# A change to a kernel

A Trainium2 kernel in raw Bass. Each change is traced through the code before it is run; then its result is given, and at the end why.

## The inputs

The reference program's inputs, by name, type and shape:

~~~text
x: float32 [16, 56, 256]
ctx_1024: float32 [16, 1500, 128]
mask_BxS2_bf1: bool [16, 1500]
L0_xattn_Wq: float32 [256, 2048]
L0_xattn_Wk: float32 [128, 1024]
L0_xattn_Wv: float32 [128, 1024]
L0_xattn_Wo: float32 [2048, 256]
L0_ffn_factors: float32 [8, 256, 256]
L0_ffn_bias: float32 [256]
L1_xattn_Wq: float32 [256, 2048]
L1_xattn_Wk: float32 [128, 2048]
L1_xattn_Wv: float32 [128, 2048]
L1_xattn_Wo: float32 [2048, 256]
L1_xattn_gq: float32 [128]
L1_xattn_gk: float32 [128]
L1_ffn_w_router: float32 [256, 16]
L1_ffn_we1: float32 [16, 256, 128]
L1_ffn_we3: float32 [16, 256, 128]
L1_ffn_we2: float32 [16, 128, 256]
L1_ffn_ws1: float32 [256, 512]
L1_ffn_ws3: float32 [256, 512]
L1_ffn_ws2: float32 [512, 256]
~~~

## The kernel

This version passes the check below. Parts that the changes do not touch are left out, as marked.

~~~python
import collections
import itertools
from collections import namedtuple
from contextlib import ExitStack
import concourse.bass as bass
from concourse import mybir
F32 = mybir.dt.float32
F32R = mybir.dt.float32r
BF16 = mybir.dt.bfloat16
U8 = mybir.dt.uint8
ALU = mybir.AluOpType
ACT = mybir.ActivationFunctionType
AX = mybir.AxisListType
B, QS, D = 16, 56, 256
S, C = 1500, 128
H, HD, G0 = 16, 128, 8
KT, NT = 125, 12
QW, HALF = H * QS, H * QS // 2
TT, NTT = 112, 8
KC = D // 128
RANK, E, HS = 8, 16, 512
NEXP = E + HS // 128
TOPK = 4
LN_EPS = 1e-5
# ... lines 25 to 30 left out
NPROD, NPROD_ACT, LAG_N, NLOW = 5, 2, 3, 4
# ... lines 32 to 34 left out
JOBS, STEP_JOBS = [], {}
def plan():
    made = collections.Counter()
    def add(kind, b):
        JOBS.append(Job(kind, b, made[kind, b]))
        made[kind, b] += 1
        return len(JOBS) - 1
    STEP_JOBS[-1, 0] = [add(kind, 0) for kind in "M" * (2 * NT) + "TT"]
# ... lines 43 to 51 stand in the diff
    return JOBS.index(Job(kind, b, i))
def first_of(b, kind):
    return job_at(kind, b, 0)
def last_of(b, kinds):
    return max(n for t in range(NT) for n in STEP_JOBS.get((b, t), []) if JOBS[n].kind in kinds) if b >= 0 else 2 * NT - 1
ORDER = [("S", 0, 0), ("S", 0, 1), ("S", 1, 0), ("S", 1, 1), ("D", 0, 0), ("E", 0, 0), ("E", 0, 1)]
ORDER += [("S", t, half) for t in range(2, NT) for half in range(2)]
assert len(ORDER) % 3 == 0
def need(eng, sem, value):
    if isinstance(value, int) and value <= 0:
        return
    eng.wait_ge(sem, value)
def layer_norm_vector(dve, m, s):
    for j in range(NTT):
        dve.bn_stats(m.stats[:, j, :], m.x[:, j, :]).then_inc(s.ln_stats, 1)
    dve.wait_ge(s.ln_stats, NTT)
    for j in range(NTT):
        dve.bn_aggr(m.meanvar[:, j, :], m.stats[:, j, :]).then_inc(s.ln_aggr, 1)
    dve.wait_ge(s.ln_aggr, NTT)
    dve.tensor_scalar(m.vareps[:, :], m.meanvar[:, :, 1], LN_EPS, None, ALU.add).then_inc(s.ln_var, 1)
    dve.wait_ge(s.ln_std, 1)
    dve.reciprocal(m.rstd[:, :], m.std[:, :]).then_inc(s.ln_rstd, 1)
    dve.wait_ge(s.ln_rstd, 1)
    for j in range(NTT):
        dve.tensor_scalar(m.xn[:, j, :], m.x[:, j, :], m.meanvar[:, j, 0:1], m.rstd[:, j:j + 1],
                          ALU.subtract, ALU.mult).then_inc(s.xn, 1)
def layer_norm_scalar(act, m, s):
    act.wait_ge(s.ln_var, 1)
    act.activation(m.std[:, :], m.vareps[:, :], ACT.Sqrt).then_inc(s.ln_std, 1)
LN_SEMAPHORES = ["ln_stats", "ln_aggr", "ln_var", "ln_std", "ln_rstd", "xn"]
def semaphores(sem, tag, names):
    return namedtuple("Semaphores", names)(*[sem(f"{tag}_{n}") for n in names])
class Buffers:
    pass
class Banks:
    def __init__(self, jobs, sems, count=8):
        self.jobs, self.sems, self.count = jobs, sems, count
    def number(self, n):
        return sum(j[0] == self.jobs[n][0] for j in self.jobs[:n + 1])
    def wait_free(self, pe, n):
        if n >= self.count:
            pe.wait_ge(self.sems[self.jobs[n - self.count][0]], self.number(n - self.count))
def before_attention(nc, m, a, tag, sem):
    s = semaphores(sem, tag, LN_SEMAPHORES + ["ld_x", "ld_mask", "ld_const", "ld_w0", "ld_w1", "const", "ready", "on_act", "on_dve", "xnT",
                 "fold", "g_hi", "mcount"])
    jobs = [("act", "fold", i) for i in range(8)]
# ... lines 98 to 101 left out
    banks = Banks(jobs, {"act": s.on_act, "dve": s.on_dve})
    with ExitStack() as ctx:
        sb = lambda n, sh, dt: ctx.enter_context(nc.sbuf_tensor(f"{tag}_{n}", sh, dt))
        bk = [ctx.enter_context(nc.psum_tensor(f"{tag}_bk{i}", [128, 512], F32)) for i in range(8)]
# ... lines 106 to 112 left out
        block = ctx.enter_context(nc.Block())
        @block.sync
        def _(sp):
            sp.dma_start(wqT[:, :, :], a.wqT0).then_inc(s.ld_w0, 16)
            sp.dma_start(wkT0[:, :, :], a.wkT0).then_inc(s.ld_w0, 16)
            sp.dma_start(m.x[:, :, :], a.x).then_inc(s.ld_x, 16)
            sp.dma_start(wkT1[:, :, :], a.wkT1).then_inc(s.ld_w1, 16)
            sp.dma_start(masku[:, :, :], a.mask_cols).then_inc(s.ld_mask, 16)
            sp.dma_start(m.ident[:, :], a.ident).then_inc(s.ld_const, 16)
            sp.dma_start(m.row_of[:, :], a.row_of).then_inc(s.ld_const, 16)
        @block.scalar
        def _(act):
            layer_norm_scalar(act, m, s)
            for n, (who, kind, i) in enumerate(jobs):
                bank = bk[n % 8]
                if kind == "fold":
                    act.wait_ge(s.ready, n + 1)
                    act.activation(fold[:, 2 * i:2 * i + 2, :, :], bank[:, :], ACT.Copy, scale=SCALE).then_inc(s.on_act, 1)
                elif kind == "gram":
                    act.wait_ge(s.ready, n + 1)
                    act.activation(m.norm_hi[:, 512 * i:512 * i + 512], bank[:, :], ACT.Copy).then_inc(s.g_hi, 1)
                elif kind == "turn":
                    act.wait_ge(s.ready, n + 1)
                    act.activation(m.xnT[:, i // 2, HALF * (i % 2):HALF * (i % 2) + HALF], bank[:, 0:HALF],
                                   ACT.Copy).then_inc(s.on_act, 1)
                elif who == "act":
                    act.wait_ge(s.ready, n + 1)
                    h, half = i // 2, i % 2
                    act.activation(m.qs[:, 8 * half:8 * half + 8, h, :],
                                   bank[:, 0:HALF].rearrange("p (b q) -> p b q", q=QS), ACT.Copy).then_inc(s.on_act, 1)
        @block.vector
        def _(dve):
# ... lines 145 to 155 left out
            for n, (who, kind, i) in enumerate(jobs):
# ... lines 157 to 160 left out
                if kind == "gram":
                    dve.wait_ge(s.g_hi, i + 1)
                    cols = slice(512 * i, 512 * i + 512)
# ... lines 164 to 172 left out
        def _(pe):
            for n, (who, kind, i) in enumerate(jobs):
                bank = bk[n % 8]
                banks.wait_free(pe, n)
                if kind == "fold":
                    if i == 0:
                        pe.wait_ge(s.ld_w0, 32)
                    for c in range(4):
                        h, kc = 2 * i + c // 2, c % 2
# ... lines 182 to 194 left out
                elif kind == "turn":
                    if i == 0:
                        pe.wait_ge(s.ld_const, 32)
                        pe.wait_ge(s.xn, NTT)
# ... lines 199 to 202 left out
                else:
                    if i == 0:
                        pe.wait_ge(s.on_act, 12)
# ... lines 206 to 209 left out
                last.then_inc(s.ready, 1)
def batches(eng, body):
    for b in range(B):
        body(b, b % 2, b + 1 < B, b + 2 < B)
def tile_ahead(lag, b, t):
    if t + lag < NT:
        return [(b, t + lag)]
    return [(b + 1, t + lag - NT)] if b + 1 < B else []
def first_attention(nc, m, a, tag, sem):
# ... lines 219 to 233 stand in the diff
        P = [sb(f"probs{i}", [KT, QW], F32) for i in range(NP)]
        acc = sb("acc", [KT, QW], F32)
        top = sb("top", [KT, QW], F32)
        negmax = sb("negmax", [TT, QBLK], F32)
        shift = [sb(f"shift{i}", [TT, QW], F32R) for i in range(2)]
        prod = [sb(f"prod{i}", [KT, 4, C], F32) for i in range(NPROD)]
        prod_act = [sb(f"prod_act{i}", [KT, 4, C], F32) for i in range(NPROD_ACT)]
        msq = sb("msq", [KT, NT, H], F32)
        side = [psum(f"side{i}", [128, 512]) for i in range(3)]
        slots = psum("slots", [128, 3, 512])
        psO = psum("psO", [128, 2, 512])
        block = ctx.enter_context(nc.Block())
        def bank_of(kind, t, half):
            return slots[:, ORDER.index((kind, t, half)) % 3, :]
        def wait_bank(pe, b, kind, t, half):
            at = ORDER.index((kind, t, half)) - 3
            while True:
# ... lines 251 to 254 left out
                kind, t, half = ORDER[at]
                if kind == "S" and b < B:
                    return pe.wait_ge(s.probs, 2 * (NT * b + t) + half + 1)
                if kind == "D" and b > 0:
                    return pe.wait_ge(s.inv, b)
                if kind == "E" and b > 0:
# ... lines 261 to 267 stand in the diff
                need(sp, s.ctx_lo, NLOW * b)
                sp.dma_start(land[:, :], a.ctxT[:, b, :]).then_inc(s.ld_land, 16)
            def load_nat(b):
                need(sp, s.pv, NT * (b - 1))
                need(sp, s.xq, b - 1)
                sp.dma_start(nat[b % 2][:, :, :], a.ctxN[b, :, :, :]).then_inc((s.ld_nat0, s.ld_nat1)[b % 2], 16)
            load_land(0)
            load_nat(0)
            load_land(1)
            for b in range(1, B):
# ... lines 278 to 283 stand in the diff
                act.wait_ge(s.ld_land, 16 * (b + 1))
                if b >= 2:
                    act.wait_ge(s.scores, 2 * NT * (b - 1))
                    act.wait_ge(s.side_pe, last_of(b - 2, "NA") + 1)
                act.activation(chi[b % 2][:, :], land[:, :], ACT.Copy).then_inc(s.ctx_hi, 1)
                act.activation(qhi[b % 2][:, :], m.qs[:, b, :, :].rearrange("p h q -> p (h q)"), ACT.Copy).then_inc(s.q_hi, 1)
            def nat_high(b):
                act.wait_ge((s.ld_nat0, s.ld_nat1)[b % 2], 16 * (b // 2) + 16)
                if b > 0:
                    act.wait_ge(s.side_dve, number(last_of(b - 1, "NA"), "MTNA"))
                act.activation(xq[:, :, :], nat[b % 2][:, :, :], ACT.Copy).then_inc(s.nat_hi, 1)
            def add_up(n):
                b, t, at = JOBS[n].b, JOBS[n].i, number(n, "A") - 1
                act.wait_ge(s.side_dve, number(n, "MTNA"))
# ... lines 298 to 302 left out
                last.then_inc(s.sum_act, 1)
            def norms_out(b):
                act.wait_ge(s.sum_dve, NBLK * (b + 1))
                act.wait_ge(s.sum_act, NT * (b + 1))
                act.activation(m.rk[:, b, :, :], msq[:, :, :], ACT.Copy, bias=RMS_EPS, scale=1.0 / HD).then_inc(s.rk_pre, 1)
            def exp(b, t):
# ... lines 309 to 313 left out
                for i in range(2):
                    act.wait_ge(s.scores, 2 * (NT * b + t) + i + 1)
                    act.activation(P[t % NP][:, HALF * i:HALF * i + HALF], bank_of("S", t, i)[0:KT, 0:HALF], ACT.Exp,
                                   bias=m.mask_bias[:, b, t:t + 1]).then_inc(s.probs, 1)
            def values_out(b):
                act.wait_ge(s.pv, NT * b + NT)
                dst = m.qs[:, b, :, :].rearrange("p (a h) q -> p a (h q)", a=2)
                act.activation(dst, psO[:, :, 0:HALF], ACT.Copy, scale=m.valid[:, b:b + 1]).then_inc(s.o_raw, 1)
# ... lines 322 to 325 left out
            for b in range(B):
                for t in range(NT):
                    if t == NT - 1 and b + 2 < B:
                        high_parts(b + 2)
                    for tile in tile_ahead(1, b, t):
                        exp(*tile)
# ... lines 332 to 337 stand in the diff
                    nat_high(b + 1)
        @block.gpsimd
        def _(pool):
            def context_low(b, i):
                pool.wait_ge(s.ctx_hi, b + 1)
                cols = slice(S // NLOW * i, S // NLOW * (i + 1))
                pool.tensor_tensor(clo[b % 2][:, cols], land[:, cols], chi[b % 2][:, cols].bitcast(F32),
                                   ALU.subtract).then_inc(s.ctx_lo, 1)
            def query_low(b):
# ... lines 347 to 349 left out
                pool.tensor_tensor(qlo[b % 2][:, :], m.qs[:, b, :, :].rearrange("p h q -> p (h q)"),
                                   qhi[b % 2][:, :].bitcast(F32), ALU.subtract).then_inc(s.q_lo, 1)
            def add(b, t):
                pool.wait_ge(s.probs, 2 * (NT * b + t + 1))
                if t == 1:
                    need(pool, s.den, b)
                    pool.tensor_tensor(acc[:, :], P[0][:, :], P[1][:, :], ALU.add).then_inc(s.acc, 1)
                else:
                    pool.wait_ge(s.acc, (NT - 1) * b + t - 1)
                    pool.tensor_tensor(acc[:, :], acc[:, :], P[t % NP][:, :], ALU.add).then_inc(s.acc, 1)
            def halve(n):
                buf = prod[(number(n, "N") - 1) % NPROD]
                pool.wait_ge(s.side_dve, number(n, "MTNA"))
                pool.tensor_tensor(buf[:, :, 0:C // 2], buf[:, :, 0:C // 2], buf[:, :, C // 2:C], ALU.add).then_inc(s.half_sum, 1)
# ... lines 364 to 379 left out
        def _(dve):
            def keep_max(n):
                b, t, half = JOBS[n].b, JOBS[n].i // 2, JOBS[n].i % 2
                cols = slice(HALF * half, HALF * half + HALF)
                bank = side[n % 3][0:KT, 0:HALF]
                bias = m.mask_bias[:, b, t:t + 1]
# ... lines 386 to 441 left out
            def invert(b):
                dve.wait_ge(s.den, b + 1)
                dve.reciprocal(m.inv[0:QBLK, :], bank_of("D", 0, 0)[0:QBLK, 0:TT]).then_inc(s.inv, 1)
# ... lines 445 to 473 left out
        def _(pe):
            def scores_half(b, t, half):
# ... lines 476 to 481 left out
                cols = slice(HALF * half, HALF * half + HALF)
# ... lines 483 to 486 left out
                pe.matmul(out, m.ones_r[:, :], shift[b % 2][:, cols], start=False, stop=True).then_inc(s.scores, 1)
            def values_half(b, t, half):
# ... lines 489 to 493 left out
                cols = slice(HALF * half, HALF * half + HALF)
                last = pe.matmul(psO[:, half, 0:HALF], nat[b % 2][:, t, :], P[t % NP][:, cols], start=t == 0, stop=t == NT - 1)
                if half == 1:
                    last.then_inc(s.pv, 1)
            def sums(b):
                pe.wait_ge(s.acc, (NT - 1) * (b + 1))
                wait_bank(pe, b + 1, "D", 0, 0)
# ... lines 501 to 514 left out
            def side_job(n):
# ... lines 516 to 519 left out
                if kind == "M":
# ... lines 521 to 523 left out
                        pe.wait_ge(s.q_hi, b + 1)
                    last = pe.matmul(bank[0:KT, 0:HALF], chi[b % 2][:, KT * t:KT * t + KT],
                                     qhi[b % 2][:, HALF * half:HALF * half + HALF], start=True, stop=True)
                elif kind == "T":
                    if i == 0:
                        side_done(pe, last_of(b - 1, "M"))
# ... lines 530 to 535 stand in the diff
                    pe.matmul(bank[0:KT, :], chi[b % 2][:, keys], m.norm_lo[:, cols], start=True, stop=False)
                    last = pe.matmul(bank[0:KT, :], chi[b % 2][:, keys], m.norm_hi[:, cols], start=False, stop=True)
                last.then_inc(s.side_pe, 1)
            for n in STEP_JOBS[-1, 0]:
                side_job(n)
            for half in range(2):
# ... lines 542 to 563 left out
def second_attention(nc, m, a, tag, sem):
    s = semaphores(sem, tag, [
# ... lines 566 to 568 left out
    with ExitStack() as ctx:
        sb = lambda n, sh, dt: ctx.enter_context(nc.sbuf_tensor(f"{tag}_{n}", sh, dt))
        psum = lambda n, sh: ctx.enter_context(nc.psum_tensor(f"{tag}_{n}", sh, F32))
        land = sb("land", [C, S], F32)
        chi = [sb(f"chi{i}", [C, S], F32R) for i in range(2)]
        clo = [sb(f"clo{i}", [C, S], F32R) for i in range(2)]
        nat = [sb(f"nat{i}", [KT, NT, C], F32) for i in range(2)]
# ... lines 576 to 584 left out
        block = ctx.enter_context(nc.Block())
        @block.sync
        def _(sp):
            def load_land(b):
                need(sp, s.ctx_lo, b)
                sp.dma_start(land[:, :], a.ctxT[:, bass.ds(b, 1), :]).then_inc(s.ld_land, 16)
            def load_nat(b, par):
                need(sp, s.pv, NT * (b - 1))
                sp.dma_start(nat[par][:, :, :], a.ctxN[bass.ds(b, 1), :, :, :]).then_inc((s.ld_nat0, s.ld_nat1)[par], 16)
            def body(b, par, nxt, nxt2):
                if nxt:
                    load_nat(b + 1, 1 - par)
                if nxt2:
                    load_land(b + 2)
            load_land(0)
            load_nat(0, 0)
            load_land(1)
            batches(sp, body)
        @block.scalar
        def _(act):
# ... lines 605 to 636 left out
        def _(pool):
# ... lines 638 to 640 left out
            def add(b, par, t):
                pool.wait_ge(s.probs, NT * b + t + 1)
                if t == 1:
                    need(pool, s.den, b)
                    pool.tensor_tensor(acc[:, :], P[0][:, :], P[1][:, :], ALU.add).then_inc(s.acc, 1)
                else:
                    pool.wait_ge(s.acc, (NT - 1) * b + t - 1)
                    pool.tensor_tensor(acc[:, :], acc[:, :], P[t % NP][:, :], ALU.add).then_inc(s.acc, 1)
# ... lines 649 to 657 left out
        def _(dve):
            def scale_scores(b, par, t):
# ... lines 660 to 662 left out
                rk = m.rk[:, bass.ds(b, 1), t, :].rearrange("p o (a h) -> p (o a) h", a=2).unsqueeze(3)
# ... lines 664 to 669 left out
            def invert(b):
                dve.wait_ge(s.den, b + 1)
                need(dve, s.o_done, 2 * b)
                for half in range(2):
                    dve.reciprocal(inv[:, half, :], norm_banks[:, half, 0:HALF]).then_inc(s.inv, 1)
# ... lines 675 to 698 left out
        def _(pe):
            def scores_half(b, par, t, half):
                if half == 0:
                    if t == 0:
                        pe.wait_ge(s.ctx_lo, b + 1)
# ... lines 704 to 706 left out
                cols = slice(HALF * half, HALF * half + HALF)
# ... lines 708 to 713 left out
            def values_half(b, par, t, half):
# ... lines 715 to 719 left out
                cols = slice(HALF * half, HALF * half + HALF)
                last = pe.matmul(psO[:, half, 0:HALF], nat[par][:, t, :], P[t % NP][:, cols], start=t == 0, stop=t == NT - 1)
                if half == 1:
                    last.then_inc(s.pv, 1)
# ... lines 724 to 736 left out
                        if half == 1 and t == 0 and not start:
                            sums(b - 1)
                    for half in range(2):
                        values_half(b, par, t, half)
            for t in range(LAG):
                for half in range(2):
# ... lines 743 to 766 stand in the diff
        bias = sb("bias", [TT, D], F32)
        wq = sb("wq", [128, KC, H * HD], F32)
# ... lines 769 to 924 stand in the diff
                 "x_hi", "x_lo", "w_hi", "w_lo", "h_hi", "h_lo"])
    jobs = [("act", "vo", i) for i in range(8)]
    jobs += [("act", "outT", i) for i in range(4)]
    jobs += [("dve", "out", i) for i in range(4)]
    jobs += [("act", "turn", i) for i in range(4)]
    jobs += [("dve", "route", 0)]
    banks = Banks(jobs, {"act": s.on_act, "dve": s.on_dve})
    with ExitStack() as ctx:
        sb = lambda n, sh, dt: ctx.enter_context(nc.sbuf_tensor(f"{tag}_{n}", sh, dt))
        bk = [ctx.enter_context(nc.psum_tensor(f"{tag}_bk{i}", [128, 512], F32)) for i in range(8)]
        wvT = sb("wvT", [HD, H, C], F32)
        wo = sb("wo", [HD, H, D], F32)
        vo = sb("vo", [C, H, D], F32)
        yT = m.xnT
# ... lines 939 to 958 left out
        block = ctx.enter_context(nc.Block())
# ... lines 960 to 968 left out
        def _(sp):
            sp.dma_start(wvT[:, :, :], a.wvT1).then_inc(s.ld_wv, 16)
            sp.dma_start(wo[:, :, :], a.wo1).then_inc(s.ld_wo, 16)
            sp.dma_start(wr[:, :, :], a.w_router).then_inc(s.ld_r, 16)
            sp.dma_start(tri[:, :, :], a.tri.to_broadcast([TT, E, E])).then_inc(s.ld_r, 16)
            def body(e, par, more):
                need(sp, s.w_lo, e - 1)
                sp.dma_start(we[par][:, :], a.experts[bass.ds(e, 1), :, :]).then_inc((s.ld_e0, s.ld_e1)[par], 16)
            experts(sp, body)
            sp.wait_ge(s.add, NTT * NEXP)
            sp.dma_start(out, m.x[:, :, :]).then_inc(s.st_out, 16)
            sp.wait_ge(s.st_out, 16)
        @block.scalar
        def _(act):
# ... lines 983 to 1006 left out
            def body(e, par, more):
                if more:
                    weights_high(e + 1, 1 - par)
                for half in range(2):
# ... lines 1011 to 1013 left out
                    cols = slice(HALF * half, HALF * half + HALF)
# ... lines 1015 to 1019 left out
        def _(pool):
            pool.wait_ge(s.x_hi, 1)
            pool.tensor_tensor(xlo[:, :, :], m.xnT[:, :, :], xhi[:, :, :].bitcast(F32), ALU.subtract).then_inc(s.x_lo, 1)
            def body(e, par, more):
                need(pool, s.y, 4 * (e - 1))
                pool.wait_ge(s.w_hi, e + 1)
                pool.tensor_tensor(wlo[par][:, :], we[par][:, :], whi[par][:, :].bitcast(F32), ALU.subtract).then_inc(s.w_lo, 1)
            experts(pool, body)
        @block.vector
        def _(dve):
# ... lines 1030 to 1073 left out
            def body(e, par, more):
                for half in range(2):
# ... lines 1076 to 1080 left out
                    cols = slice(HALF * half, HALF * half + HALF)
# ... lines 1082 to 1095 left out
        def _(pe):
            for n, (who, kind, i) in enumerate(jobs):
# ... lines 1098 to 1124 left out
                else:
                    pe.wait_ge(s.on_act, 16)
# ... lines 1127 to 1131 left out
                last.then_inc(s.ready, 1)
# ... lines 1133 to 1159 left out
def build(nc, a, out):
    with ExitStack() as ctx:
        sb = lambda n, sh, dt: ctx.enter_context(nc.sbuf_tensor(n, sh, dt))
        sem = lambda n: ctx.enter_context(nc.semaphore(n))
        m = Buffers()
        m.qs = sb("qs", [128, B, H, QS], F32)
        m.rk = sb("rk", [KT, B, NT, H], F32)
        m.ident = sb("ident", [128, 128], F32)
        m.ones = sb("ones", [128, 128], F32)
# ... lines 1169 to 1183 stand in the diff
            m.mask_bias = for_first("mask_bias", [KT, B, NT], F32)
            m.valid = for_first("valid", [128, B], F32)
            m.norm_hi = for_first("norm_hi", [C, NG * 512], F32R)
# ... lines 1187 to 1194 stand in the diff
    import numpy as np
    import concourse.bacc as bacc
    from concourse import mybir as _mybir
    from concourse.bass_utils import run_bass_kernel_spmd as run
    i = {k: np.asarray(v) for k, v in inputs.items()}
    c = np.ascontiguousarray
    ctx = i["ctx_1024"]
    mask = i["mask_BxS2_bf1"].view(np.uint8)
    heads = lambda w, n: c(w.reshape(w.shape[0], n, 128).transpose(2, 1, 0))
# ... lines 1204 to 1207 left out
    side = lambda w: w.reshape(-1, 2, 128, 128).transpose(0, 2, 1, 3).reshape(-1, 128, 256)
# ... lines 1209 to 1234 left out
~~~

## The check

Each version is built for the chip and then run in the instruction-level simulator with its race detector on. The run must end, and the outputs must be finite and agree with the reference within bounds. A version can fail by a data race, a semaphore race, a deadlock, NaN or inf, wrong values, a read of memory that it has not written, or a refusal by the build. The simulator fills memory that was never written with NaN and refuses most reads of bytes that still belong to an earlier tile.

## Change 1, to the kernel above

~~~diff
--- before.py
+++ after.py
@@ -43,9 +43,11 @@
     for b in range(B):
         for t in range(NT):
             STEP_JOBS[b, t] = [add(kind, b + 1 if kind in "MT" else b) for kind in STEPS[t] if kind in "NA" or b + 1 < B]
+            if b == B - 1 and 3 <= t < 3 + G0:
+                STEP_JOBS[b, t].append(add("V", b))
     assert all(made[kind, b] == n for b in range(B) for kind, n in zip("MTNA", (2 * NT, 2, NBLK, NT)))
 plan()
-COUNTS = {kinds: list(itertools.accumulate(job.kind in kinds for job in JOBS)) for kinds in ("N", "A", "MTNA")}
+COUNTS = {kinds: list(itertools.accumulate(job.kind in kinds for job in JOBS)) for kinds in ("N", "A", "V", "MTNA")}
 def number(n, kinds):
     return COUNTS[kinds][n]
 def job_at(kind, b, i):
@@ -219,15 +221,15 @@
     s = semaphores(sem, tag, [
         "ld_land", "ld_nat0", "ld_nat1", "ctx_hi", "ctx_lo", "q_hi", "q_lo", "nat_hi", "xq", "shift",
         "scores", "probs", "pv", "acc", "den", "inv", "spread", "o_raw", "o_done",
-        "side_pe", "side_dve", "half_sum", "sum_dve", "sum_act", "rk_pre"])
+        "ld_wv", "ld_wo", "side_pe", "side_dve", "side_act", "half_sum", "sum_dve", "sum_act", "rk_pre"])
     NP = 3
     with ExitStack() as ctx:
         sb = lambda n, sh, dt: ctx.enter_context(nc.sbuf_tensor(f"{tag}_{n}", sh, dt))
         psum = lambda n, sh: ctx.enter_context(nc.psum_tensor(f"{tag}_{n}", sh, F32))
-        land = sb("land", [C, S], F32)
+        land = m.land
         chi = [sb(f"chi{i}", [C, S], F32R) for i in range(2)]
         clo = [sb(f"clo{i}", [C, S], F32R) for i in range(2)]
-        nat = [sb(f"nat{i}", [KT, NT, C], F32) for i in range(2)]
+        nat = [m.spare[0:KT, 0:NT * C].rearrange("p (t c) -> p t c", c=C), sb("nat1", [KT, NT, C], F32)]
         xq = sb("xq", [KT, NT, C], F32R)
         qhi = [sb(f"qhi{i}", [C, QW], F32R) for i in range(2)]
         qlo = [sb(f"qlo{i}", [C, QW], F32R) for i in range(2)]
@@ -261,7 +263,10 @@
                     return pe.wait_ge(s.o_done, 2 * b - 1 + half)
                 at -= 3
         def side_done(eng, n):
-            eng.wait_ge(s.side_dve, number(n, "MTNA"))
+            if JOBS[n].kind == "V":
+                eng.wait_ge(s.side_act, number(n, "V"))
+            else:
+                eng.wait_ge(s.side_dve, number(n, "MTNA"))
         @block.sync
         def _(sp):
             def load_land(b):
@@ -278,6 +283,11 @@
                 load_nat(b)
                 if b + 1 < B:
                     load_land(b + 1)
+            sp.wait_ge(s.ctx_lo, NLOW * B)
+            sp.dma_start(m.wvT[:, :, :], a.wvT0).then_inc(s.ld_wv, 16)
+            sp.wait_ge(s.pv, NT * (B - 1))
+            sp.wait_ge(s.side_pe, last_of(B - 2, "MTNA") + 1)
+            sp.dma_start(m.vo[:, :, :], a.wo0).then_inc(s.ld_wo, 16)
         @block.scalar
         def _(act):
             def high_parts(b):
@@ -332,6 +342,10 @@
                     for n in STEP_JOBS[b, t]:
                         if JOBS[n].kind == "A":
                             add_up(n)
+                        if JOBS[n].kind == "V":
+                            i = JOBS[n].i
+                            act.wait_ge(s.side_pe, n + 1)
+                            act.activation(m.vo[:, 2 * i:2 * i + 2, :], side[n % 3][:, :], ACT.Copy).then_inc(s.side_act, 1)
                 values_out(b)
                 norms_out(b)
                 if b + 1 < B:
@@ -530,6 +544,11 @@
                     for c in range(4):
                         j = 4 * i + c
                         last = pe.transpose(bank[0:TT, KT * c:KT * c + KT], top[:, TT * j:TT * j + TT], m.ident[0:KT, 0:KT])
+                elif kind == "V":
+                    pe.wait_ge(s.ld_wv, 16)
+                    pe.wait_ge(s.ld_wo, 16)
+                    for c in range(2):
+                        last = pe.matmul(bank[:, D * c:D * c + D], m.wvT[:, i, :], m.vo[:, 2 * i + c, :], start=True, stop=True)
                 else:
                     t, g = (i // DVE_G, i % DVE_G) if kind == "N" else (i, DVE_G)
                     keys, cols = slice(KT * t, KT * t + KT), slice(512 * g, 512 * g + 512)
@@ -743,24 +762,54 @@
                     scores_half(0, 0, t, half)
             batches(pe, body)
             sums(B - 1)
+MID = [("y", 0, 0), ("y", 0, 1), ("y", 1, 0), ("o", 0, 0), ("o", 0, 1), ("ya", 1, 1)]
+MID += [("t1", 0, 0), ("t1", 0, 1), ("f", 0, 0), ("f", 0, 1), ("y", 1, 1), ("t2", 0, 0), ("t2", 0, 1), ("o", 1, 0), ("o", 1, 1)]
+for h in range(H + 1):
+    MID += [("q", 0, h)] if h < H else []
+    MID += [("ms", 0, h - 1)] if h >= 1 else []
+    MID += [("t1", 1, 0), ("t1", 1, 1), ("f", 1, 0), ("f", 1, 1)] if h == 5 else []
+    MID += [("t2", 1, 0), ("t2", 1, 1)] if h == 10 else []
+for h in range(H + 6):
+    MID += [("q", 1, h)] if h < H else []
+    MID += [("ms", 1, h - 1)] if 1 <= h <= H else []
+    MID += [("r", 0, h - 5)] if 5 <= h < H + 5 else []
+    MID += [("k", 0, h - 6)] if h >= 6 else []
+for h in range(H + 1):
+    MID += [("r", 1, h)] if h < H else []
+    MID += [("k", 1, h - 1)] if h >= 1 else []
+RING = [job for job in MID if job[0] not in ("ms", "ya")]
+NRING = 7
+TAKEN_BY = {"y": "act", "t1": "act", "t2": "act", "q": "act", "k": "act", "o": "dve", "f": "dve", "r": "dve"}
+def taken(job):
+    return sum(TAKEN_BY[j[0]] == TAKEN_BY[job[0]] for j in RING[:RING.index(job) + 1])
+def layer_norm_half_vector(dve, m, s, half):
+    tiles = range(4 * half, 4 * half + 4)
+    for j in tiles:
+        dve.bn_stats(m.stats[:, j, :], m.x[:, j, :]).then_inc(s.ln_stats, 1)
+    for j in tiles:
+        dve.wait_ge(s.ln_stats, j + 1)
+        dve.bn_aggr(m.meanvar[:, j, :], m.stats[:, j, :]).then_inc(s.ln_aggr, 1)
+    four = slice(4 * half, 4 * half + 4)
+    dve.wait_ge(s.ln_aggr, 4 * half + 4)
+    dve.tensor_scalar(m.vareps[:, four], m.meanvar[:, four, 1], LN_EPS, None, ALU.add).then_inc(s.ln_var, 1)
+    dve.wait_ge(s.ln_std, half + 1)
+    dve.reciprocal(m.rstd[:, four], m.std[:, four]).then_inc(s.ln_rstd, 1)
+    dve.wait_ge(s.ln_rstd, half + 1)
+    for j in tiles:
+        dve.tensor_scalar(m.xn[:, j, :], m.x[:, j, :], m.meanvar[:, j, 0:1], m.rstd[:, j:j + 1],
+                          ALU.subtract, ALU.mult).then_inc(s.xn, 1)
+def layer_norm_half_scalar(act, m, s, half):
+    four = slice(4 * half, 4 * half + 4)
+    act.wait_ge(s.ln_var, half + 1)
+    act.activation(m.std[:, four], m.vareps[:, four], ACT.Sqrt).then_inc(s.ln_std, 1)
 def between_layers(nc, m, a, tag, sem):
     s1 = semaphores(sem, tag + "1", LN_SEMAPHORES)
     s2 = semaphores(sem, tag + "2", LN_SEMAPHORES)
-    s = semaphores(sem, tag, ["ld_x", "ld_wv", "ld_wo", "ld_fac", "ld_bias", "ld_wq", "ld_wk", "ld_g", "ready", "on_act", "on_dve", "fac",
-                 "gain", "rk_std", "rk_inv", "q", "sq", "ms", "std", "rinv", "qn", "qf", "q_out", "bias"])
-    jobs = [("act", "vo", i) for i in range(8)]
-    jobs += [("act", "outT", i) for i in range(4)]
-    jobs += [("dve", "out", i) for i in range(4)]
-    jobs += [("act", "turn", i) for i in range(4)]
-    jobs += [("dve", "ffn", j) for j in range(NTT)]
-    jobs += [("act", "turn2", i) for i in range(4)]
-    banks = Banks(jobs, {"act": s.on_act, "dve": s.on_dve})
+    s = semaphores(sem, tag, ["ld_fac", "ld_bias", "ld_wq", "ld_wk", "ld_g", "ready", "on_act", "on_dve", "fac", "gain",
+                 "zero", "ident_r", "bias", "rk_std", "rk_inv", "sq", "ms", "std", "rinv", "r_hi", "r_lo", "qn"])
     with ExitStack() as ctx:
         sb = lambda n, sh, dt: ctx.enter_context(nc.sbuf_tensor(f"{tag}_{n}", sh, dt))
         bk = [ctx.enter_context(nc.psum_tensor(f"{tag}_bk{i}", [128, 512], F32)) for i in range(8)]
-        wvT = sb("wvT", [HD, G0, C], F32)
-        wo = sb("wo", [HD, H, D], F32)
-        vo = sb("vo", [C, H, D], F32)
         yT = m.xnT
         fac = sb("fac", [128, KC, RANK, D], F32)
         fsum = sb("fsum", [128, KC, D], F32)
@@ -769,156 +818,179 @@
         wkT = sb("wkT", [HD, H, C], F32)
         gains = sb("gains", [HD, 2], F32)
         gain = sb("gain", [HD, 1], F32)
+        ident_r = sb("ident_r", [128, 128], F32R)
         sq = [sb(f"sq{i}", [HD, HALF], F32) for i in range(2)]
-        std = [sb(f"std{i}", [HD, HALF], F32) for i in range(2)]
+        std = [sb(f"std{i}", [H, HALF], F32) for i in range(2)]
+        rinv = [sb(f"rinv{i}", [H, HALF], F32) for i in range(2)]
+        rhi = [sb(f"rhi{i}", [128, HALF], F32R) for i in range(2)]
+        rlo = [sb(f"rlo{i}", [128, HALF], F32R) for i in range(2)]
         qn = [sb(f"qn{i}", [HD, HALF], F32) for i in range(2)]
         block = ctx.enter_context(nc.Block())
-        NQ = 2 * H
-        first_q = len(jobs)
+        bank_of = lambda job: bk[RING.index(job) % NRING]
+        qs_of = lambda half, h: m.qs[:, 8 * half:8 * half + 8, h, :]
+        wide = lambda bank: bank[:, 0:HALF].rearrange("p (b q) -> p b q", q=QS)
         @block.sync
         def _(sp):
-            sp.dma_start(wvT[:, :, :], a.wvT0).then_inc(s.ld_wv, 16)
-            sp.dma_start(m.x[:, :, :], a.x).then_inc(s.ld_x, 16)
-            sp.dma_start(wo[:, :, :], a.wo0).then_inc(s.ld_wo, 16)
             sp.dma_start(fac[:, :, :, :], a.factors).then_inc(s.ld_fac, 16)
             sp.dma_start(bias[:, :], a.bias.to_broadcast([TT, D])).then_inc(s.ld_bias, 16)
+            sp.dma_start(gains[:, :], a.gains).then_inc(s.ld_g, 16)
             sp.dma_start(wq[:, :, :], a.wq1).then_inc(s.ld_wq, 16)
             sp.dma_start(wkT[:, :, :], a.wkT1).then_inc(s.ld_wk, 16)
-            sp.dma_start(gains[:, :], a.gains).then_inc(s.ld_g, 16)
+        @block.gpsimd
+        def _(pool):
+            for i in range(2):
+                pool.memset(rhi[i][:, :].bitcast(F32), 0.0).then_inc(s.zero, 1)
+                pool.memset(rlo[i][:, :].bitcast(F32), 0.0).then_inc(s.zero, 1)
+            pool.wait_ge(s.ld_bias, 16)
+            for half in range(2):
+                pool.wait_ge(s1.xn, 4 * half + 4)
+                four = m.x[:, 4 * half:4 * half + 4, :]
+                pool.tensor_tensor(four, four, bias[:, :].unsqueeze(1).to_broadcast([TT, 4, D]), ALU.add).then_inc(s.bias, 1)
         @block.scalar
         def _(act):
-            for n, (who, kind, i) in enumerate(jobs):
-                if kind == "turn" and i == 0:
-                    layer_norm_scalar(act, m, s1)
+            def root(half):
+                act.wait_ge(s.ms, H * half + H)
+                act.activation(std[half][:, :], bk[7][0:H, 0:HALF], ACT.Sqrt, bias=m.eps[0:H, 0:1], scale=1.0 / HD).then_inc(s.std, 1)
+            def round_inverse(half):
+                act.wait_ge(s.rinv, half + 1)
+                act.wait_ge(s.zero, 4)
+                act.activation(rhi[half][0:H, :], rinv[half][:, :], ACT.Copy).then_inc(s.r_hi, 1)
+            act.activation(ident_r[:, :], m.ident[:, :], ACT.Copy).then_inc(s.ident_r, 1)
+            for job in MID:
+                kind, half, i = job
+                cols = slice(HALF * half, HALF * half + HALF)
+                if job == ("t1", 0, 0) or job == ("q", 0, 3):
+                    layer_norm_half_scalar(act, m, s1, half if kind == "t1" else 1)
+                if job == ("y", 1, 1) or job == ("q", 0, 8):
+                    layer_norm_half_scalar(act, m, s2, 0 if kind == "y" else 1)
+                if job == ("q", 0, 13):
                     act.activation(m.rk[:, :, :, :], m.rk[:, :, :, :], ACT.Sqrt).then_inc(s.rk_std, 1)
-                if kind == "turn2" and i == 0:
-                    layer_norm_scalar(act, m, s2)
-                if who != "act":
+                if job == ("q", 1, 2):
+                    round_inverse(0)
+                if job == ("k", 0, 11):
+                    round_inverse(1)
+                if kind == "ms" and i == H - 1:
+                    root(half)
+                if TAKEN_BY.get(kind) != "act":
                     continue
-                bank = bk[n % 8]
-                act.wait_ge(s.ready, n + 1)
-                if kind == "vo":
-                    act.activation(vo[:, 2 * i:2 * i + 2, :], bank[:, :], ACT.Copy).then_inc(s.on_act, 1)
-                elif kind == "outT":
-                    act.activation(yT[:, i // 2, HALF * (i % 2):HALF * (i % 2) + HALF], bank[:, 0:HALF],
-                                   ACT.Copy).then_inc(s.on_act, 1)
-                else:
-                    act.activation(m.xnT[:, i // 2, HALF * (i % 2):HALF * (i % 2) + HALF], bank[:, 0:HALF],
-                                   ACT.Copy).then_inc(s.on_act, 1)
-            for n in range(NQ + 3):
-                if n < NQ:
-                    act.wait_ge(s.q, n + 1)
-                    need(act, s.ms, n - 1)
-                    act.activation(sq[n % 2][:, :], bk[n % 4][:, 0:HALF], ACT.Square).then_inc(s.sq, 1)
-                if 1 <= n <= NQ:
-                    act.wait_ge(s.ms, n)
-                    need(act, s.rinv, n - 2)
-                    act.activation(std[(n - 1) % 2][:, :], bk[4 + (n - 1) % 2][:, 0:HALF], ACT.Sqrt, bias=m.eps[:, 0:1],
-                                   scale=1.0 / HD).then_inc(s.std, 1)
-                if n >= 3:
-                    k = n - 3
-                    act.wait_ge(s.qf, k + 1)
-                    act.activation(m.qs[:, 8 * (k % 2):8 * (k % 2) + 8, k // 2, :],
-                                   bk[6 + k % 2][:, 0:HALF].rearrange("p (b q) -> p b q", q=QS), ACT.Copy).then_inc(s.q_out, 1)
+                bank = bank_of(job)
+                act.wait_ge(s.ready, RING.index(job) + 1)
+                if kind == "y":
+                    act.activation(yT[:, i, cols], bank[:, 0:HALF], ACT.Copy).then_inc(s.on_act, 1)
+                elif kind in ("t1", "t2"):
+                    act.activation(m.xnT[:, i, cols], bank[:, 0:HALF], ACT.Copy).then_inc(s.on_act, 1)
+                elif kind == "q":
+                    need(act, s.ms, H * half + i - 1)
+                    act.activation(sq[i % 2][:, :], bank[:, 0:HALF], ACT.Square).then_inc(s.sq, 1)
+                    act.activation(qs_of(half, i), wide(bank), ACT.Copy).then_inc(s.on_act, 1)
+                else:
+                    act.activation(qs_of(half, i), wide(bank), ACT.Copy).then_inc(s.on_act, 1)
         @block.vector
         def _(dve):
-            dve.wait_ge(s.ld_x, 16)
+            def invert(half):
+                dve.wait_ge(s.std, half + 1)
+                dve.reciprocal(rinv[half][:, :], std[half][:, :]).then_inc(s.rinv, 1)
+                dve.wait_ge(s.r_hi, half + 1)
+                dve.wait_ge(s.zero, 4)
+                dve.tensor_tensor(rlo[half][0:H, :], rinv[half][:, :], rhi[half][0:H, :].bitcast(F32), ALU.subtract).then_inc(s.r_lo, 1)
             dve.wait_ge(s.ld_fac, 16)
             dve.tensor_reduce(fsum[:, :, :], fac[:, :, :, :].rearrange("p k r d -> p k d r"), AX.X, ALU.add).then_inc(s.fac, 1)
             dve.wait_ge(s.ld_g, 16)
             dve.tensor_scalar(gain[:, :], gains[:, 0:1], gains[:, 1:2], SCALE, ALU.mult, ALU.mult).then_inc(s.gain, 1)
-            for n, (who, kind, i) in enumerate(jobs):
-                bank = bk[n % 8]
-                if kind == "turn" and i == 0:
-                    dve.wait_ge(s.on_dve, 4)
-                    layer_norm_vector(dve, m, s1)
-                    dve.wait_ge(s.ld_bias, 16)
-                    dve.wait_ge(s1.xn, NTT)
-                    dve.tensor_tensor(m.x[:, :, :], m.x[:, :, :], bias[:, :].unsqueeze(1).to_broadcast([TT, NTT, D]),
-                                      ALU.add).then_inc(s.bias, 1)
+            for job in RING:
+                kind, half, i = job
+                if TAKEN_BY[kind] != "dve":
+                    continue
+                if job == ("r", 0, 0):
+                    invert(0)
+                    dve.wait_ge(s.gain, 1)
                     dve.wait_ge(s.rk_std, 1)
-                    dve.reciprocal(m.rk[:, :, :, :], m.rk[:, :, :, :]).then_inc(s.rk_inv, 1)
-                if kind == "turn2" and i == 0:
-                    dve.wait_ge(s.on_dve, 4 + NTT)
-                    layer_norm_vector(dve, m, s2)
-                if who != "dve":
-                    continue
-                dve.wait_ge(s.ready, n + 1)
-                if kind == "out":
-                    dve.tensor_tensor(m.x[:, 2 * i:2 * i + 2, :], bank[0:TT, :].rearrange("p (j d) -> p j d", d=D),
-                                      m.x[:, 2 * i:2 * i + 2, :], ALU.add).then_inc(s.on_dve, 1)
-                else:
-                    if i == 0:
-                        dve.wait_ge(s.bias, 1)
-                    dve.scalar_tensor_tensor(m.x[:, i, :], bank[0:TT, 0:D], float(RANK) ** -0.5, m.x[:, i, :],
+                if job == ("r", 0, 12):
+                    invert(1)
+                bank = bank_of(job)
+                dve.wait_ge(s.ready, RING.index(job) + 1)
+                if kind == "o":
+                    two = m.x[:, 4 * half + 2 * i:4 * half + 2 * i + 2, :]
+                    dve.tensor_tensor(two, bank[0:TT, :].rearrange("p (j d) -> p j d", d=D), two, ALU.add).then_inc(s.on_dve, 1)
+                    if i == 1:
+                        dve.wait_ge(s.on_dve, taken(job))
+                        layer_norm_half_vector(dve, m, s1, half)
+                elif kind == "f":
+                    dve.wait_ge(s.bias, half + 1)
+                    two = m.x[:, 4 * half + 2 * i:4 * half + 2 * i + 2, :]
+                    dve.scalar_tensor_tensor(two, bank[0:TT, :].rearrange("p (j d) -> p j d", d=D), float(RANK) ** -0.5, two,
                                              ALU.mult, ALU.add).then_inc(s.on_dve, 1)
-            dve.wait_ge(s.gain, 1)
-            for n in range(NQ):
-                dve.wait_ge(s.std, n + 1)
-                need(dve, s.qf, n - 1)
-                dve.reciprocal(qn[n % 2][:, :], std[n % 2][:, :]).then_inc(s.rinv, 1)
-                dve.wait_ge(s.rinv, n + 1)
-                dve.scalar_tensor_tensor(qn[n % 2][:, :], bk[n % 4][:, 0:HALF], gain[:, 0:1], qn[n % 2][:, :],
-                                         ALU.mult, ALU.mult).then_inc(s.qn, 1)
+                    if i == 1:
+                        dve.wait_ge(s.on_dve, taken(job))
+                        dve.wait_ge(s1.xn, 4 * half + 4)
+                        layer_norm_half_vector(dve, m, s2, half)
+                else:
+                    need(dve, s.ready, RING.index(("k", half, i - 2)) + 1 if i >= 2 else 0)
+                    if half == 1 and i < 2:
+                        dve.wait_ge(s.ready, RING.index(("k", 0, H - 2 + i)) + 1)
+                    dve.wait_ge(s.on_act, taken(("q", half, i)))
+                    dve.scalar_tensor_tensor(qn[i % 2][:, :].rearrange("p (b q) -> p b q", q=QS), wide(bank), gain[:, 0:1],
+                                             qs_of(half, i), ALU.mult, ALU.mult).then_inc(s.on_dve, 1)
+                    if half == 0:
+                        dve.reciprocal(m.rk[:, i, :, :], m.rk[:, i, :, :]).then_inc(s.rk_inv, 1)
         @block.tensor
         def _(pe):
-            for n, (who, kind, i) in enumerate(jobs):
-                bank = bk[n % 8]
-                banks.wait_free(pe, n)
-                if kind == "vo":
-                    if i == 0:
-                        pe.wait_ge(s.ld_wv, 16)
-                        pe.wait_ge(s.ld_wo, 16)
+            for job in MID:
+                kind, half, i = job
+                cols = slice(HALF * half, HALF * half + HALF)
+                if kind == "ms":
+                    pe.wait_ge(s.sq, H * half + i + 1)
+                    if half == 1 and i == 0:
+                        pe.wait_ge(s.std, 1)
+                    pe.matmul(bk[7][:, 0:HALF], m.row_of[:, 127 - i:255 - i], sq[i % 2][:, :], start=i == 0, stop=i == H - 1).then_inc(s.ms, 1)
+                    continue
+                n = RING.index(("y", half, i) if kind == "ya" else job)
+                bank = bk[n % NRING]
+                if n >= NRING and job != ("y", 1, 1):
+                    old = RING[n - NRING]
+                    pe.wait_ge(s.on_act if TAKEN_BY[old[0]] == "act" else s.on_dve, taken(old))
+                if kind in ("y", "ya"):
+                    heads = {"ya": range(0, H // 2), "y": range(H // 2 if (half, i) == (1, 1) else 0, H)}[kind]
+                    for h in heads:
+                        last = pe.matmul(bank[:, 0:HALF], m.vo[:, h, 128 * i:128 * i + 128], qs_of(half, h), start=h == 0, stop=h == H - 1)
+                    if kind == "ya":
+                        continue
+                elif kind == "o":
+                    pe.wait_ge(s.on_act, taken(("y", half, 1)))
+                    for c in range(4):
+                        j = 4 * half + 2 * i + c // 2
+                        last = pe.transpose(bank[0:TT, 128 * c:128 * c + 128], yT[:, c % 2, TT * j:TT * j + TT], m.ident[:, :])
+                elif kind in ("t1", "t2"):
+                    pe.wait_ge((s1 if kind == "t1" else s2).xn, 4 * half + 4)
+                    for c in range(4):
+                        j = 4 * half + c
+                        last = pe.transpose(bank[:, TT * c:TT * c + TT], m.xn[:, j, 128 * i:128 * i + 128], m.ident[0:TT, 0:TT])
+                elif kind == "f":
+                    pe.wait_ge(s.on_act, taken(("t1", half, 1)))
+                    pe.wait_ge(s.fac, 1)
                     for c in range(2):
-                        last = pe.matmul(bank[:, D * c:D * c + D], wvT[:, i, :], wo[:, 2 * i + c, :], start=True, stop=True)
-                elif kind == "outT":
-                    if i == 0:
-                        pe.wait_ge(s.on_act, 8)
-                    for h in range(H):
-                        last = pe.matmul(bank[:, 0:HALF], vo[:, h, 128 * (i // 2):128 * (i // 2) + 128],
-                                         m.qs[:, 8 * (i % 2):8 * (i % 2) + 8, h, :], start=h == 0, stop=h == H - 1)
-                elif kind == "out":
-                    if i == 0:
-                        pe.wait_ge(s.on_act, 12)
-                    for c in range(4):
-                        j = 2 * i + c // 2
-                        last = pe.transpose(bank[0:TT, 128 * c:128 * c + 128], yT[:, c % 2, TT * j:TT * j + TT], m.ident[:, :])
-                elif kind in ("turn", "turn2"):
-                    if i == 0:
-                        pe.wait_ge(s1.xn if kind == "turn" else s2.xn, NTT)
-                    for c in range(4):
-                        j = 4 * (i % 2) + c
-                        last = pe.transpose(bank[:, TT * c:TT * c + TT], m.xn[:, j, 128 * (i // 2):128 * (i // 2) + 128],
-                                            m.ident[0:TT, 0:TT])
-                else:
-                    if i == 0:
-                        pe.wait_ge(s.on_act, 16)
-                        pe.wait_ge(s.fac, 1)
+                        j = 4 * half + 2 * i + c
+                        for kc in range(KC):
+                            last = pe.matmul(bank[0:TT, D * c:D * c + D], m.xnT[:, kc, TT * j:TT * j + TT], fsum[:, kc, :],
+                                             start=kc == 0, stop=kc == KC - 1)
+                elif kind == "q":
+                    pe.wait_ge(s.on_act, taken(("t2", half, 1)))
+                    if half == 0 and i == 0:
+                        pe.wait_ge(s.ld_wq, 16)
                     for kc in range(KC):
-                        last = pe.matmul(bank[0:TT, 0:D], m.xnT[:, kc, TT * i:TT * i + TT], fsum[:, kc, :],
+                        last = pe.matmul(bank[:, 0:HALF], wq[:, kc, HD * i:HD * i + HD], m.xnT[:, kc, cols],
                                          start=kc == 0, stop=kc == KC - 1)
+                elif kind == "r":
+                    pe.wait_ge(s.r_lo, half + 1)
+                    pe.wait_ge(s.ident_r, 1)
+                    one = ident_r[:, i:i + 1].to_broadcast([128, 128])
+                    pe.matmul(bank[:, 0:HALF], one, rlo[half][:, :], start=True, stop=False)
+                    last = pe.matmul(bank[:, 0:HALF], one, rhi[half][:, :], start=False, stop=True)
+                else:
+                    pe.wait_ge(s.on_dve, taken(("r", half, i)))
+                    pe.wait_ge(s.ld_wk, 16)
+                    last = pe.matmul(bank[:, 0:HALF], wkT[:, i, :], qn[i % 2][:, :], start=True, stop=True)
                 last.then_inc(s.ready, 1)
-            pe.wait_ge(s.on_act, 20)
-            pe.wait_ge(s.on_dve, 4 + NTT)
-            pe.wait_ge(s.ld_wq, 16)
-            pe.wait_ge(s.ld_wk, 16)
-            for n in range(NQ + 3):
-                if n < NQ:
-                    need(pe, s.qn, n - 3)
-                    for kc in range(KC):
-                        last = pe.matmul(bk[n % 4][:, 0:HALF], wq[:, kc, HD * (n // 2):HD * (n // 2) + HD],
-                                         m.xnT[:, kc, HALF * (n % 2):HALF * (n % 2) + HALF], start=kc == 0, stop=kc == KC - 1)
-                    last.then_inc(s.q, 1)
-                if 1 <= n <= NQ:
-                    pe.wait_ge(s.sq, n)
-                    need(pe, s.std, n - 2)
-                    pe.matmul(bk[4 + (n - 1) % 2][:, 0:HALF], m.ones[:, :], sq[(n - 1) % 2][:, :],
-                              start=True, stop=True).then_inc(s.ms, 1)
-                if n >= 3:
-                    k = n - 3
-                    pe.wait_ge(s.qn, k + 1)
-                    need(pe, s.q_out, k - 1)
-                    pe.matmul(bk[6 + k % 2][:, 0:HALF], wkT[:, k // 2, :], qn[k % 2][:, :], start=True, stop=True).then_inc(s.qf, 1)
 def after_attention(nc, m, a, out, tag, sem):
     s = semaphores(sem, tag, LN_SEMAPHORES + ["ld_wv", "ld_wo", "ld_r", "ready", "on_act", "on_dve", "logit", "exp", "rt", "cw", "st",
                  "ld_e0", "ld_e1", "h1", "h3", "silu", "hid", "y", "add", "cwe", "st_out",
@@ -1169,15 +1241,19 @@
         m.row_of = sb("row_of", [128, 255], F32)
         m.inv = sb("inv", [128, TT], F32)
         m.eps = sb("eps", [128, 1], F32)
+        m.x = sb("x", [TT, NTT, D], F32)
         def with_norm_buffers(run, *args):
             with ExitStack() as inner:
                 add = lambda n, sh: inner.enter_context(nc.sbuf_tensor(f"{args[0]}_{n}", sh, F32))
-                if run is before_attention:
-                    m.x = add("x", [TT, NTT, D])
                 m.xn, m.xnT = add("xn", [TT, NTT, D]), add("xnT", [128, KC, QW])
                 m.stats, m.meanvar = add("stats", [TT, NTT, 6]), add("meanvar", [TT, NTT, 2])
                 m.vareps, m.std, m.rstd = add("vareps", [TT, NTT]), add("std", [TT, NTT]), add("rstd", [TT, NTT])
                 run(*args[1:])
+        kept = ExitStack()
+        m.spare = kept.enter_context(nc.sbuf_tensor("spare", [128, H * D], F32))
+        m.land = kept.enter_context(nc.sbuf_tensor("land", [C, S], F32))
+        m.vo = m.spare[:, :].rearrange("p (h d) -> p h d", d=D)
+        m.wvT = m.land[:, 0:G0 * C].rearrange("p (g c) -> p g c", c=C)
         with ExitStack() as only:
             for_first = lambda n, sh, dt: only.enter_context(nc.sbuf_tensor(n, sh, dt))
             m.ones_r = for_first("ones_r", [TT, KT], F32R)
@@ -1187,8 +1263,8 @@
             m.norm_lo = for_first("norm_lo", [C, NG * 512], F32R)
             with_norm_buffers(before_attention, "pre", nc, m, a, "pre", sem)
             first_attention(nc, m, a, "l0", sem)
-        m.x = sb("x", [TT, NTT, D], F32)
         with_norm_buffers(between_layers, "mid", nc, m, a, "mid", sem)
+        kept.close()
         second_attention(nc, m, a, "l1", sem)
         with_norm_buffers(after_attention, "post", nc, m, a, out, "post", sem)
 def kernel(**inputs):
~~~

### Trace

1. Hunks.
 - `plan`: adds "V" jobs at b = 15, t = 3..10. `COUNTS` gains "V".
 - `first_attention`: three semaphores; `land` becomes `m.land`; `nat[0]` becomes a view of `m.spare`; `side_done` splits by kind.
 - Its sync queue: loads wvT into land and wo into spare.
 - ACT copies V banks into `m.vo`; PE gains V matmuls.
 - `between_layers`: rewritten over `MID`/`RING`, seven ring banks plus bk[7]; LN in halves; Pool memsets and bias; one inverse per half, spread by matmul.
 - `build`: x allocated once; spare and land kept until after "mid".

2. Job counting. V never enters "MTNA", so DVE counts stay. `side_pe` counts all jobs, and ACT waits `side_pe >= n + 1`. The assert checks only M, T, N, A. The PE bank wait (lines 516-519) and the DVE dispatch (445-473) are left out. The rewritten `side_done` sends a V predecessor to `side_act`. Whether an unseen `else` on DVE takes a V job cannot be read here.

3. Is land free at the wvT load? `sp.wait_ge(s.ctx_lo, NLOW * B)` is 64. Each `context_low` waits `ctx_hi`, so ACT's `chi` copy precedes it. Land's readers are done. wvT takes 8 × 128 = 1024 of 1500 floats.

4. Is spare free at the wo load? nat[0] serves even b, last 14. `s.pv >= 180` is the end of b = 14's values. The other reader is the copy to xq and whatever raises `s.xq`. `load_nat` demands xq, while the new code demands `side_pe` past every job of b = 14's steps. PE reuses three side banks, so its last N/A job there follows DVE's take of earlier N jobs of b = 14, which need xq. That order is transitive, subject to unseen lines. b = 15 uses the separate nat1.

5. V in place: PE reads `m.vo[:, 2i]` and `[2i+1]`, i from 0 to 7, then ACT overwrites the same two after `side_pe`. No later V reads them. Each matmul fills 256 columns of a 512-column bank; the second `start` clears bits only, and neither half accumulates later. PE stalls on `ld_wo` in b = 15, whose conditions were issued in b = 14, so no cycle. The A and V jobs on ACT follow the step order of PE.

6. Space in first_attention, bytes per partition. Persistent: qs 57344, rk 12288, ident 512, ones 512, row_of 1020, inv 448, eps 4, x 8192 = 80320. Kept: 16384 + 6000. First-only: 500 + 768 + 64, plus norm_hi and norm_lo at 8192 each if NG is 4 (16 heads × 128 / 512) = 17716. Local: chi and clo 24000, nat1 6144, xq 6144, qhi and qlo 14336, P 10752, acc and top 7168, negmax 32, shift 7168, prod 10240, prod_act 4096, msq 768 = 90848. Total 211268. The Trainium skill's SBUF page gives about 208 KiB usable. It fits by about 1,500; rounding to 32 bytes adds under 300.

7. x without reload: pre loaded it and the printed LN only reads it. DVE waited for `ld_x` in the block that wrote it, and that block has ended, so dropping `ld_x` here loses nothing visible.

8. Ring start: y00 0, y01 1, y10 2, o00 3, o01 4, t1 5 and 6, f 7 and 8, y11 9 (bank 2). "ya" opens bank 2 after `on_act >= 3`, which is y10's copy. Heads 0..7 go there, then y11 adds 8..15 with `start=h == 0` false. Between them come banks 5, 6, 0, 1, so the open group is untouched.

9. Does yT, being xnT, get overwritten early? ACT's t1(0,0) waits ready 6, after both o transposes of half 0. y(1,*) writes only half 1's columns. t2 waits ready beyond f's reads. q of half 0 reads columns that half 1's t1 does not write.

10. LN halves: DVE order is o0, LN1(0), f0, LN2(0), o1, LN1(1), f1, LN2(1). ACT gives roots at t1(0,0), y(1,1), q(0,3), q(0,8): the same order. LN2(0) rewrites xn[0:4] only after f's ready, which follows t1's transposes; `s1.xn` guards meanvar and rstd. At q(0,8) ACT waits on f11, which PE issues at h = 5, and its bank owners are already taken. Pool's bias waits `s1.xn` 4 or 8 and f waits `s.bias`, so x has one writer at a time.

11. q and ms: sq[i % 2] waits ms ≥ 16·half + i − 1: i = 2 needs 1, half 1 i = 0 needs 15 (ms 14 done). ms puts its sum on row i, provided row_of's one column is 127 (its use before is not printed). ms(1,0) waits `std >= 1`, after ACT has read bk[7].

12. Inverses: DVE enters invert(0) on reaching r(0,0) before waiting for ready, and needs std 1. ACT gives r_hi at q(1,2), before r(0,0) at h = 5. invert(1) sits at r(0,12), h = 17; ACT's root(1) is at ms(1,15), h = 16, and round_inverse(1) precedes k(0,11). k(0,10) needs only r(0,10). No cycle. r(0,12)'s bank was r(0,9)'s.

13. r and k: qn[i % 2] waits k(i−2); half 1's first two wait k(0,14) and k(0,15). qs is written by q, read by r after `on_act`, then written by k after `on_dve`. r has one PSUM tensor input, as the PSUM page demands. rk reciprocals run i = 0..15, and B is 16, after `rk_std`.

14. Rows 16..127 of rhi and rlo: are they NaN under a contraction of 128? Four Pool memsets write zeros, and both writers wait `zero >= 4` before r_lo. The zeros enter through a bitcast of an F32R buffer. Zero is exact under rounding, but whether the builder accepts it is not stated. The stationary broadcast has partition step one and free step zero; the Trainium skill does not forbid it.

15. Weighing: every printed order closes. The riskiest new access is the wo DMA over nat[0], closed by `sp.wait_ge(s.pv, NT * (B - 1))` with the `side_pe` wait. Remaining doubts are the unseen DVE dispatch of V, the narrow space and the memset through a bitcast. The forecast is a pass.

Verdict before the run: it passes the check (chance of passing: 77 in 100).

### Result

The version passed the check. It also gave the right result on a Trainium2 chip.

## Why change 1 passed

A near version deadlocked:

~~~text
DeadlockException: Deadlock detected!
simulate(): machine quiescent with 6 timeline(s) still parked — deadlock:
  Core 0: DVE waits for ACT, ACT waits for PE, PE waits for DVE.
  The program has branches, so an instruction said to be still to come may never run.
  Core 0: DVE is stuck at I-16257 (EventSemaphore, just before kernel.py:895): mid_r_hi (Sem178) is 1 and must be >= 2. ACT I-16034 (Activation, kernel.py:857) would add 1, but comes 2 instructions after I-16031, where ACT is stuck.
[cut]
~~~

From that version to this one:

~~~diff
--- before.py
+++ after.py
@@ -868,5 +868,5 @@
                 if job == ("q", 1, 2):
                     round_inverse(0)
-                if job == ("k", 0, 13):
+                if job == ("k", 0, 11):
                     round_inverse(1)
                 if kind == "ms" and i == H - 1:
~~~

The near version broke at the second inverse, a handshake between queues that must meet in the right position. DVE runs `invert(1)` on reaching `("r", 0, 12)`: it raises `rinv` to 2, then waits `s.r_hi` for 2 before it takes r(0,12) or anything later. Only ACT's `round_inverse(1)` supplies that second increment.

`if job == ("k", 0, 11):` keeps it right. ACT gets there after taking k(0,10), whose matmul waits for `taken(("r", half, i))` of r(0,10). DVE takes r(0,10) and r(0,11) before `invert(1)`, so nothing ahead of `round_inverse(1)` on ACT needs r(0,12).

In the near version the call stood at `("k", 0, 13)`, so ACT first had to take k(0,12). PE issues that matmul only after DVE has taken r(0,12), and DVE was parked before it. The message shows this ring: DVE waits for ACT, ACT for PE, PE for DVE, with `mid_r_hi` at 1 and needing 2. I-16031, where ACT is stuck, is likely its wait for or copy of k(0,12); the message does not name it.

The message shows the rule at work, since ACT's increment sits behind the instruction where ACT is stuck: each queue issues in order, and its waits block everything behind them.

The trace in hindsight. The forecast was right. Step 12 decided it: "k(0,10) needs only r(0,10)" is the fact that breaks the ring, and its h values (17 for r(0,12), 16 for root(1)) and the bank of r(0,9) recount correctly. Step 6's sum of 211268 recounts, which leaves about 1,500.

Steps 2 and 4 rested on left-out lines (DVE's dispatch, the raise of `xq`), as did step 5 on the PE order. Step 11 took `row_of`'s contents as a condition. The pass settles that the build accepts the space and the memset through a bitcast, and that the unseen DVE dispatch tolerates V jobs; the chip's right result agrees.

To carry over. When a change makes one queue pause mid-list for a value that another queue supplies at a fixed place in its own list, check that no job the supplier must finish first depends on the job the first queue is holding back. Here one needs the last k taken before `round_inverse(1)` to belong to an r taken before `invert(1)`.
